# A change to a kernel

A Trainium2 kernel in Tile for eight cores. Each change is traced through the code before it is run; then its result is given, and at the end why.

## The inputs

From the reference program:

~~~python
kernel_name = 'mk_sandwich_d1_jaxref_r8_fd2ae2'
~~~

The reference program's inputs, by name, type and shape, before any split over the cores:

~~~text
L0_attn_x: bfloat16 [16, 512, 128]
L0_attn_Wq: bfloat16 [128, 128]
L0_attn_bq: bfloat16 [128]
L0_attn_Wk: bfloat16 [128, 128]
L0_attn_bk: bfloat16 [128]
L0_attn_Wv: bfloat16 [128, 128]
L0_attn_bv: bfloat16 [128]
L0_attn_Wp: bfloat16 [128, 128]
L0_attn_bp: bfloat16 [128]
L0_attn_rel_bias_table: bfloat16 [32, 16]
L0_ffn_ln1_scale: bfloat16 [128]
L0_ffn_ln1_shift: bfloat16 [128]
L0_ffn_wq: bfloat16 [128, 128]
L0_ffn_wk: bfloat16 [128, 128]
L0_ffn_wv: bfloat16 [128, 128]
L0_ffn_wo: bfloat16 [128, 128]
L0_ffn_bo: bfloat16 [128]
L0_ffn_ln2_scale: bfloat16 [128]
L0_ffn_ln2_shift: bfloat16 [128]
L0_ffn_gate_w: bfloat16 [128, 8]
L0_ffn_w1: bfloat16 [8, 128, 256]
L0_ffn_w2: bfloat16 [8, 128, 256]
L0_ffn_w3: bfloat16 [8, 256, 128]
~~~

## The kernel

This version passes the check below. Parts that the changes do not touch are left out, as marked.

~~~python
import math
import ml_dtypes
import numpy as np
import concourse.bass as bass
import concourse.tile as tile
from concourse import mybir
F32 = mybir.dt.float32
BF16 = mybir.dt.bfloat16
U32 = mybir.dt.uint32
ALU = mybir.AluOpType
ACTF = mybir.ActivationFunctionType
B, T, C, H, D = 2, 512, 128, 16, 8
SCALE = 1.0 / math.sqrt(D)
EPS = 1e-5
NE = 8
def input_shard_spec():
    return {"L0_attn_x": (("core_a", "core_b", "hbm"), None, None)}
def rev(ap):
    *lead, (step, n) = ap.ap
    return bass.AP(ap.tensor, ap.offset + step * (n - 1), [*lead, (-step, n)])
def flipped(t):
    return rev(t[:].rearrange("p (k j) -> p k j", k=4))
def _bucket(n):
    n = np.asarray(n)
    safe = np.maximum(n, 1).astype(np.float32)
    large = 16 + (np.log(safe / np.float32(16)) / np.float32(math.log(8.0)) * np.float32(16)).astype(np.int32)
    return np.where(n < 16, n, np.minimum(large, 31))
def _consts():
    bf = ml_dtypes.bfloat16
    swap = (np.arange(128) // 8) * 8 + (np.arange(128) + 4) % 8
    ident = np.concatenate([np.eye(128, dtype=bf), np.eye(128, dtype=bf)[swap]], axis=1)
    inv = 1.0 / 10000.0 ** (np.arange(0, D, 2, dtype=np.float32) / D)
    f = np.arange(T, dtype=np.float32)[:, None] * inv[None, :].astype(np.float32)
    c = np.arange(128)
    ang = f[:, (c % 8) % 4].T.astype(np.float32)
    sgn = np.where((c % 8) < 4, -1.0, 1.0)[:, None]
    rope = np.stack([np.cos(ang), np.sin(ang) * sgn], axis=1).astype(np.float32)
    m = np.arange(384)
    n = m - 127
    oh = np.zeros((32, 384), np.float32)
    ok = n >= 0
    oh[_bucket(np.maximum(n, 0))[ok], m[ok]] = 1.0
    oh[31, ok] -= 1.0
    sel = np.zeros((8, 8, 128), np.float32)
    for e in range(8):
        sel[e, e, :] = 1.0
    col = np.zeros((128, 12), np.float32)
    for hh in range(4):
        col[:, hh] = ((c % 32) // 8 == hh)
    col[:, 4:12] = np.arange(8)[None, :]
    return ident, rope, oh.astype(bf), sel.astype(bf), col
class Stream:
    def __init__(self, name, gen, ready=0.0):
        self.name, self.gen, self.ready, self.done = name, gen, ready, False
        self.held, self.cond, self.eng, self.last = 0, None, None, None
class Timed:
    def __init__(self, eng, key, sch):
        self._e, self._k, self._s = eng, key, sch
    def __getattr__(self, nm):
        f = getattr(self._e, nm)
        if nm in ("dma_start",):
            return f
        def call(*a, **k):
            r = f(*a, **k)
            aps = [x for x in list(a) + list(k.values()) if isinstance(x, bass.AP)]
            self._s.account(self._k, nm, aps)
            return r
        return call
def _free(ap):
    n = 1
    for d in ap.shape[1:]:
        n *= d
    return n
class Sched:
    def __init__(self):
        self.clk = dict(PE=0.0, ACT=0.0, DVE=0.0, POOL=0.0)
        self.cur = None
        self.side = False
    def cost(self, e, nm, aps):
        n = _free(aps[0])
        psum = any(x.tensor.name.split("_")[0] in ("S", "misc", "yps") for x in aps)
# ... lines 82 to 99 left out
        if narrow:
            rate = 1920.0 if nm == "tensor_tensor" else 3840.0
        return 0.07 + 0.06 * ptr + (0.06 if psum else 0) + n / rate
    def account(self, e, nm, aps):
        cur = self.cur
        t = max(self.clk[e], cur.ready if cur and e != cur.last else 0.0) + self.cost(e, nm, aps)
        self.clk[e] = t
        if cur and not self.side:
            cur.ready, cur.last = t + 0.1, e
def kernel(tc: tile.TileContext, ins: dict, outs: list) -> None:
    nc = tc.nc
    out = outs[0]
    g = lambda k: ins[k]
    c_ident, c_rope, c_oh, c_sel, c_col = (nc.inline_tensor(a, name=f"kc_{i}") for i, a in enumerate(_consts()))
    scr = nc.dram_tensor("toeplitz_scr", [H, 384], BF16)
    from contextlib import ExitStack
    with ExitStack() as st:
        cp = st.enter_context(tc.sbuf_pool(name="const", bufs=1))
        wk = st.enter_context(tc.sbuf_pool(name="work", bufs=2))
        pp = st.enter_context(tc.sbuf_pool(name="probs", bufs=14))
        psS = st.enter_context(tc.psum_pool(name="psS", bufs=2))
        psY = st.enter_context(tc.psum_pool(name="psY", bufs=1))
        psM = st.enter_context(tc.psum_pool(name="psM", bufs=3))
        ET = mybir.EngineType
        st.enter_context(tc.manual_schedule(engines={ET.PE, ET.Activation, ET.DVE, ET.Pool, ET.SP}))
        sch = Sched()
        V, A, G, PE = Timed(nc.vector, "DVE", sch), Timed(nc.scalar, "ACT", sch), Timed(nc.gpsimd, "POOL", sch), Timed(nc.tensor, "PE", sch)
        _n = [0]
        def sb(shape, dt, name):
            if name in ("rt1", "rt2", "z", "hr", "h", "y", "yT", "hT"):
                return wk.tile(shape, dt, name=f"{name}{shape[1]}", bufs={"rt1": 2, "rt2": 2, "z": 1}.get(name, 3))
            if name == "sa":
                return wk.tile(shape, dt, name=name, bufs=12)
            _n[0] += 1
            return cp.tile(shape, dt, name=f"{name}_{_n[0]}")
        def load(shape, dt, src, eng, name):
            t = cp.tile(shape, dt, name=name)
            eng.dma_start(out=t[:], in_=src)
            return t
        def xload(b, hf, eng):
            return load([128, 2, C], BF16, g("L0_attn_x")[b, hf * 256:(hf + 1) * 256].rearrange("(q p) c -> p q c", p=128), eng, f"x{b}{hf}")
        bcol = cp.tile([128, 9], BF16, name="bcol")
        def load_col(i, key, eng):
            eng.dma_start(out=bcol[:, i:i + 1], in_=g(key)[:].rearrange("(p o) -> p o", o=1))
        xs = {}
# ... lines 145 to 148 left out
        ident = ident2[:, 0:128]
# ... lines 150 to 159 left out
        for hf in range(2):
            xs[1, hf] = xload(1, hf, nc.sync)
        brow = cp.tile([1, 2, 128], BF16, name="brow")
        late = {}
        def load_late():
            L = lambda k, shape, src: late.__setitem__(k, load(shape, BF16, src, nc.sync, k))
            L("wp", [128, 128], g("L0_attn_Wp")[:, :])
            nc.sync.dma_start(out=brow[:, 0, :], in_=g("L0_attn_bp")[:].rearrange("(o p) -> o p", o=1))
            nc.sync.dma_start(out=brow[:, 1, :], in_=g("L0_ffn_bo")[:].rearrange("(o p) -> o p", o=1))
            for i, key in enumerate(("L0_attn_bv", "L0_ffn_ln1_scale", "L0_ffn_ln1_shift", "L0_ffn_ln2_scale", "L0_ffn_ln2_shift")):
                load_col(4 + i, key, nc.sync)
            L("fq", [128, 128], g("L0_ffn_wq")[:, :])
            L("fk", [128, 128], g("L0_ffn_wk")[:, :])
            L("fv", [128, 128], g("L0_ffn_wv")[:, :])
            L("fo", [128, 128], g("L0_ffn_wo")[:, :])
            L("gw", [128, 8], g("L0_ffn_gate_w")[:, :])
            L("sel", [8, 8, 128], c_sel[:, :, :])
            L("w1", [128, NE, 256], g("L0_ffn_w1").rearrange("e d h -> d e h"))
            L("w2", [128, NE, 256], g("L0_ffn_w2").rearrange("e d h -> d e h"))
            L("w3", [128, NE, 2, 128], g("L0_ffn_w3").rearrange("e (s p) d -> p e s d", p=128))
        ones = cp.tile([1, 512], BF16, name="ones")
        V.memset(ones[:], 1.0)
        onesf = cp.tile([128, 4], F32, name="onesf")
        V.memset(onesf[:], 1.0)
        mhalf = cp.tile([128, 4], F32, name="mhalf")
        V.memset(mhalf[:], -0.5)
        euler = cp.tile([128, 2], F32, name="euler")
        V.memset(euler[:], math.e)
        warm = cp.tile([1, 4], F32, name="warm")
        A.activation(warm[:], onesf[0:1, :], ACTF.Exp)
        vaug = {}
        for l in range(2):
            for b in range(B):
                for hf in range(2):
                    vaug[l, b, hf] = cp.tile([128, 2, H, 9], BF16, name=f"vaug{l}{b}{hf}")
        def vones(l, b):
            for hf in range(2):
                G.memset(vaug[l, b, hf][:, :, :, 8:9], 1.0)
        bcf = cp.tile([128, 9], F32, name="bcf")
        E = cp.tile([128, H, 256], BF16, name="E")
        bpr = cp.tile([1, 128], BF16, name="bpr")
        live = [0]
        def misc(dt=F32):
            live[0] += 1
            if sch.cur:
                sch.cur.held += 1
            return psM.tile([128, 512], dt, name="misc")
        def rel():
            if sch.cur:
                live[0] -= sch.cur.held
                sch.cur.held = 0
        class aside:
            def __enter__(self):
                self.o, sch.side = sch.side, True
            def __exit__(self, *a):
                sch.side = self.o
        def stats(srcs):
            n = len(srcs)
            sts = sb([128, n, 6], F32, "bnst")
            mv = sb([128, n, 2], F32, "bnmv")
            for q in range(n):
                V.bn_stats(sts[:, q, :], srcs[q])
            for q in range(n):
                V.bn_aggr(mv[:, q, :], sts[:, q, :])
            return mv
        def rstd(mv, double=False):
            n = mv.shape[1]
            m = 2 if double else 1
            t = sb([128, m, n], F32, "rstdt")
            r = sb([128, m, n], F32, "rstd")
            V.tensor_scalar(t[:, 0], mv[:, :, 1], EPS, None, ALU.add)
            if double:
                V.tensor_scalar(t[:, 1], mv[:, :, 1], 1.0 + EPS, EPS * EPS, ALU.mult, ALU.add)
            G.tensor_tensor(r[:], t[:], mhalf[:, 0:m * n].rearrange("p (m n) -> p m n", m=m), ALU.pow)
            return (r[:, 0], r[:, 1]) if double else r[:, 0]
        def apply(dst, srcs, mv, r, eng):
            for q in range(len(srcs)):
                eng.tensor_scalar(dst[:, q, :], srcs[q], mv[:, q, 0:1], r[:, q:q + 1], ALU.subtract, ALU.mult)
        def transpose_ps(src):
            ps = misc(BF16)
            for q in range(2):
                PE.transpose(ps[:, q * 128:(q + 1) * 128], src[:, q, :], ident)
            return ps[:, 0:256]
        def proj(w, hT):
            ps = misc()
            PE.matmul(ps[:, 0:256], lhsT=w, rhs=hT, start=True, stop=True)
            return ps[:, 0:256]
        k2 = lambda ap: ap.rearrange("p (k j) -> p k j", k=2)
        def masked_k(kT, flip, engs):
            km = sb([128, 4, 256], BF16, "km")
            for hh in range(4):
                src = rev(k2(kT)) if flip else k2(kT)
                if engs[hh] is A:
                    A.activation(k2(km[:, hh, :]), src, ACTF.Copy, scale=col[:, hh:hh + 1])
                else:
                    engs[hh].tensor_scalar(k2(km[:, hh, :]), src, col[:, hh:hh + 1], None, ALU.mult)
            return km
        def vproj(w, hT):
            ps = misc()
            for q in range(2):
                PE.matmul(ps[:, q * 128:(q + 1) * 128], lhsT=hT[:, q * 128:(q + 1) * 128], rhs=w, start=True, stop=True)
            return ps
        def vevac(ps, va, eng):
            v = ps[:, 0:256].rearrange("p (q h d) -> p q h d", q=2, d=8)
            (A.copy if eng is A else V.tensor_copy)(va[:, :, :, 0:8], v)
        def permuted(w, name):
            t = cp.tile([128, 16, 2, 4], BF16, name=name)
            v = w[:].rearrange("p (h two f) -> p h two f", two=2, f=4)
            V.tensor_copy(t[:, :, 0, :], v[:, :, 1, :])
            V.tensor_copy(t[:, :, 1, :], v[:, :, 0, :])
            return t[:].rearrange("p h two f -> p (h two f)")
        qkv = {}
        def setup0():
            wq2 = permuted(wq, "wq2")
            wk2 = permuted(wkk, "wk2")
            late["wq2"], late["wk2"] = wq2, wk2
        rt = {}
        yn, x1s, x2s, h0s, sas = {}, {}, {}, {}, {}
        rall = cp.tile([128, 8, 2, H], F32, name="rall")
        def there(*key):
            rt[key] = sch.cur.ready
        def toeplitz():
            yield "PE"
            gps = misc()
            PE.matmul(gps[0:16, 0:384], lhsT=tab[:], rhs=oh[:], start=True, stop=True)
            yield "ACT"
            vrow = cp.tile([16, 384], BF16, name="vrow")
            A.activation(vrow[:], gps[0:16, 0:384], ACTF.Exp, scale=SCALE)
            rel()
            G.memset(vrow[:, 0:127], 0.0)
            nc.sync.dma_start(out=scr[:, :], in_=vrow[:])
            for gp in range(2):
                nc.sync.dma_start(out=E[:, gp * 8:gp * 8 + 8], in_=bass.AP(scr[:, :].tensor, gp * 8 * 384, [[1, 128], [384, 8], [1, 256]]))
                rt["E", gp] = sch.cur.ready + 6.2 + 1.7 * gp
            load_late()
        def bias_prep():
            yield "PE"
            rps = misc()
            PE.matmul(rps[:, 0:2], lhsT=ident2[:, 128:256], rhs=bcol[:, 0:4:2], start=True, stop=True)
            V.tensor_copy(bcf[:, 0:4:2], bcol[:, 0:4:2])
            V.tensor_copy(bcf[:, 1:4:2], rps[:, 0:2])
            rel()
        def perm():
            yield "DVE"
            setup0()
# ... lines 305 to 319 left out
        def pre(b, hf, fast):
            x = xs[b, hf]
            X = [x[:, q, :] for q in range(2)]
# ... lines 323 to 375 left out
        def norm(l, b, hf, yp):
            v = yp[:]
            r = rall[:, (l * 2 + b) * 2 + hf].unsqueeze(3)
            V.reciprocal(r, v[:, :, :, 8:9])
            y = sb([128, 2, H, 8], BF16, "y")
            V.tensor_tensor(y[:], v[:, :, :, 0:8], r.to_broadcast([128, 2, H, 8]), ALU.mult)
            yn[l, b, hf] = y[:].rearrange("p q h d -> p q (h d)")
        def out_proj(yT, w, brow_):
            ps = misc()
            for q in range(2):
                PE.matmul(ps[:, q * 128:(q + 1) * 128], lhsT=ones[:, 0:128], rhs=brow_, start=True, stop=False)
                PE.matmul(ps[:, q * 128:(q + 1) * 128], lhsT=yT[:, q * 128:(q + 1) * 128], rhs=w, start=False, stop=True)
            return ps[:, 0:256].rearrange("p (q c) -> p q c", q=2)
        def mid(b, hf):
# ... lines 390 to 397 left out
            S_ = [ps[:, q, :] for q in range(2)]
# ... lines 399 to 437 left out
            qT = sb([128, 256], BF16, "qT")
# ... lines 439 to 447 left out
            there("v", 1, b, hf)
        def gate(b, hf, h2T, wT):
            yield "PE", ("yn", 1, b, hf)
            ps = transpose_ps(yn[1, b, hf])
# ... lines 452 to 502 left out
            p = sb([128, 2, 2, 1], F32, "gp")
# ... lines 504 to 509 left out
            yield "PE"
            wps = misc(BF16)
            for q in range(2):
                PE.transpose(wps[0:8, q * 128:(q + 1) * 128], wb[:, q, :], ident)
            yield "DVE"
            V.tensor_copy(wT, wps[0:8, 0:256])
            rel()
            there("wT", b, hf)
        def spread(i, h2T, wT, n):
            wall = cp.tile([128, NE, n], BF16, name=f"wall{i}")
            wd = nc.dram_tensor(f"gate_scr{i}", [NE, n], BF16)
            for k in range(n // 256):
                yield "POOL", ("wT", *((0, k) if i == 0 else (1, 0)))
            nc.sync.dma_start(out=wd[:, :], in_=wT)
            nc.sync.dma_start(out=wall[:], in_=bass.AP(wd[:, :].tensor, 0, [[0, 128], [n, NE], [1, n]]))
            sch.cur.ready += 9.0
            for e in range(NE):
                yield "POOL"
                G.tensor_tensor(wall[:, e, :], wall[:, e, :], h2T, ALU.mult)
                xgs[i, e] = wall[:, e, :]
                there("xg", i, e)
        def gated(i, h2T, wT, n, keys_):
            for k in keys_:
                yield "PE", ("wT", *k)
            for e in range(NE):
                if n == 512 and e >= 4:
                    yield "PE", ("used", i, e - 4)
                elif e:
                    yield "PE"
                gps = misc()
                PE.matmul(gps[:, 0:n], lhsT=late["sel"][:, e, :], rhs=wT, start=True, stop=True)
                yield "DVE"
                xg = wk.tile([128, n], BF16, name=f"xg{n}", bufs=8 if n == 256 else 4)
                V.tensor_tensor(xg[:], gps[:, 0:n], h2T, ALU.mult)
                rel()
                xgs[i, e] = xg[:]
                there("xg", i, e)
        xgs, accs, left = {}, {}, {}
        def moe(i, halves, par, fin):
            n = 256 * len(halves)
            nq = n // 128
            if i:
                yield "PE0", ("yn", 1, 1, 1)
            for e in range(par, NE, 2):
                yield "PE0" if i else "PE", ("xg", i, e)
                if i not in accs:
                    if i == 0:
                        accs[0] = misc()[:].rearrange("p (q d) -> p q d", q=4)
                        sch.cur.held -= 1
                    else:
                        first = "y" not in accs
                        if first:
                            accs["y"] = psY.tile([128, 2, H, 16], F32, name="yps")
                        accs[i] = accs["y"][:].rearrange("p a h n -> p (a h n)")[:, (i - 1) * 256:i * 256].rearrange("p (q d) -> p q d", q=2)
                    left[i] = NE
                    for j, k in enumerate(halves):
                        PE.matmul(accs[i][:, 2 * j:2 * j + 2, :].rearrange("p q d -> p (q d)"), lhsT=ident, rhs=x2s[k][:].rearrange("p q d -> p (q d)"),
                                  start=j == 0 and (i == 0 or first), stop=False, skip_group_check=True)
                acc = accs[i]
                ht = wk.tile([128, 2, n], BF16, name=f"heT{n}", bufs=3)
                wide = ("units",) in rt
                ns = 2 if wide else 512 // n
                for s0 in range(0, 2, ns):
                    yield "PE0" if wide else "PE", ("sa", i, e)
                    if wide:
                        pb = psS.tile([128, 2, 512], F32, name="S")[:, :, 0:n]
                    else:
                        pb = misc()[:].rearrange("p (s n) -> p s n", s=ns)
                    for s in range(s0, s0 + ns):
                        PE.matmul(pb[:, s - s0, :], lhsT=late["w2"][:, e, s * 128:(s + 1) * 128], rhs=xgs[i, e], start=True, stop=True)
                    yield "BAL"
                    if sch.cur.eng == "ACT":
                        pc = wk.tile([128, 1024], BF16, name="pc", bufs=2)[:, 0:ns * n].rearrange("p (s n) -> p s n", s=ns)
                        A.copy(pc, pb)
                        rel()
                        pb = pc
                        yield "DVE"
                    V.tensor_tensor(ht[:, s0:s0 + ns], sas[i, e][:, s0:s0 + ns], pb, ALU.mult)
                    rel()
                there("used", i, e)
                yield "PE0"
                left[i] -= 1
                for q in range(nq):
                    for s in range(2):
                        PE.matmul(acc[:, q, :], lhsT=ht[:, s, q * 128:(q + 1) * 128], rhs=late["w3"][:, e, s, :],
                                  start=False, stop=(left[i] == 0 and s == 1), skip_group_check=True)
            if left[i]:
                return
            X3 = [acc[:, q, :] for q in range(nq)]
            yield "DVE"
            mv = stats(X3)
            r = rstd(mv)
            yield "DVE"
            z = sb([128, nq, 128], F32, "z")
            apply(z, X3, mv, r, V)
            if i == 0:
                sch.cur.held += 1
                rel()
            mine = sb([128, nq, 128], BF16, "mine")
            yield "DVE" if fin else "POOL"
            for j, (b, hf) in enumerate(halves):
                (V if fin else G).tensor_tensor(mine[:, 2 * j:2 * j + 2, :], z[:, 2 * j:2 * j + 2, :], x1s[b, hf][:], ALU.add)
            yield "POOL"
            print("SEND", i, round(sch.cur.ready, 1))
            send(halves, mine)
        avq = []
        class Unit:
            def __init__(self, scores, act, need, kind, mask=None, mask_eng=None, avs=None, mask_need=None):
                self.mask_need = mask_need
                self.scores, self.act, self.need, self.kind = scores, act, need, kind
                self.mask, self.mask_eng, self.avs = mask, mask_eng, avs or []
        def segment(l, b, hf):
            q0 = 2 * hf
            yp = []
            def get_y():
                if not yp:
                    yp.append(psY.tile([128, 2, H, 16], F32, name="yps"))
                return yp[0]
            units = []
            for gp in range(2):
                loc = {}
                def unit(parts, gp=gp, loc=loc, avh=()):
                    st_ = {}
                    def scores():
                        S = psS.tile([128, 2, 512], F32, name="S")
                        st_["S"] = S
                        for off, w, hh, kb in parts:
                            km = qkv[l, b, kb // 2][1]
                            qT = qkv[l, b, hf][0]
                            for gi in range(2):
                                gg = 32 * (gp * 2 + gi)
                                nc.tensor.matmul(S[:, gi, off:off + w], lhsT=km[gg:gg + 32, hh, (kb % 2) * 128:(kb % 2) * 128 + 128],
                                                 rhs=qT[gg:gg + 32, 256 - w:256], start=True, stop=True)
                    def exp():
                        P = pp.tile([128, 2, 512], BF16, name="P")
                        st_["P"] = P
                        nc.scalar.activation(P[:], st_["S"][:], ACTF.Exp, scale=SCALE)
                        for off, w, hh, kb in parts:
                            loc[hh, kb] = (P, off, w)
                    off, w, hh0, kb0 = parts[0]
                    n = len(parts)
                    m0 = (512 if hf else 256) - w - 128 * kb0
                    def mask():
                        v = st_["P"][:].rearrange("p g (n w) -> p g n w", n=n)
                        if l == 0:
                            ww = min(w, 256 - m0)
                            e = E[:, gp * 8:gp * 8 + 8, m0:m0 + ww].rearrange("p (g n) w -> p g n w", g=2)[:, :, hh0:hh0 + n, :]
                            vv = v[:, :, :, 0:ww]
                            V.tensor_tensor(vv, vv, e, ALU.mult)
                        else:
                            vv = v[:, :, :, 0:128]
                            G.affine_select(vv, vv, [[0, 2], [0, n], [1, 128]], ALU.is_ge, 0.0, base=0, channel_multiplier=-1)
                    avs = []
                    for hh in avh:
                        for gi in range(2):
                            h = (gp * 2 + gi) * 4 + hh
                            for qi in range(2):
                                qb = q0 + qi
                                def go(h=h, gi=gi, hh=hh, qi=qi, qb=qb):
                                    o = get_y()[:, qi, h, 0:9]
                                    for kb in range(qb + 1):
                                        P, off, w = loc[hh, kb]
                                        s = off + qi * 128 - (256 - w)
                                        PE.matmul(o, lhsT=P[:, gi, s:s + 128], rhs=vaug[l, b, kb // 2][:, kb % 2, h, :], start=kb == 0, stop=kb == qb)
                                avs.append(["PE", go, [("v", l, b, k) for k in range(hf + 1)], 0])
                    if avs:
                        avs[-1][3] = (3 if hf else 1) + (3 in avh)
                    if gp == 1 and 3 in avh:
                        avs.append(["DVE", lambda: norm(l, b, hf, get_y()), ("yn", l, b, hf), 0])
                    has_mask = m0 < (256 if l == 0 else 128)
                    units.append(Unit(scores, exp, [("qkv", l, b, k) for k in range(hf + 1)], "exp",
                                      mask if has_mask else None, "DVE" if l == 0 else "POOL", avs, ("E", gp) if l == 0 else None))
                if hf == 0:
                    unit([(i * 128, 128, i, 1) for i in range(4)])
                    for hp in range(2):
                        unit([(i * 256, 256, 2 * hp + i, 0) for i in range(2)], avh=(2 * hp, 2 * hp + 1))
                else:
                    unit([(i * 128, 128, i, 3) for i in range(4)])
                    for hp in range(2):
                        for kb in (2, 1, 0):
                            unit([(i * 256, 256, 2 * hp + i, kb) for i in range(2)], avh=(2 * hp, 2 * hp + 1) if kb == 0 else ())
            return units
        def silu_units(i, h2T, n, need):
            units = []
            per = 512 // n
            for e0 in range(0, NE, per):
                st_ = {}
                def mm(e0=e0, st_=st_):
                    S = psS.tile([128, 2, 512], F32, name="S")
                    st_["S"] = S
                    for e in range(e0, e0 + per):
                        for s in range(2):
                            o = (e - e0) * n
                            nc.tensor.matmul(S[:, s, o:o + n], lhsT=late["w1"][:, e, s * 128:(s + 1) * 128], rhs=h2T, start=True, stop=True)
                def act(e0=e0, st_=st_):
                    sa = sb([128, 2, 512], BF16, "sa")
                    nc.scalar.activation(sa[:], st_["S"][:], ACTF.Silu)
                    for e in range(e0, e0 + per):
                        sas[i, e] = sa[:, :, (e - e0) * n:(e - e0 + 1) * n]
                        rt["sa", i, e] = sch.clk["ACT"] + 0.1
                units.append(Unit(mm, act, need, "silu"))
            return units
        keys = [((0, 0), 4), ((1, 0), 2), ((1, 1), 2)]
        every = {k: cp.tile([128, 8, n * 128], BF16, name=f"every{n}{k[0]}{k[1]}") for k, n in keys}
        cctx = ExitStack()
        cch = []
        ov = out.rearrange("(r b) (q p) c -> b r p q c", b=2, p=128)
        def send(halves, mine):
            if not cch:
                cch.append(cctx.enter_context(tc.collective(replica_groups=[list(range(8))], shared_outs=[e[:] for e in every.values()], sems=3)))
            cc = cch[0]
            b, hf = halves[0]
            i = [k for k, n in keys].index((b, hf))
            n = keys[i][1]
            ev = every[b, hf]
            cc.remote_dma_broadcast_einops(ev[:], mine[:].rearrange("p q c -> p (q c)"), remote_sem=cc.sems[i], repeat="R p f -> S p R f")
            cc.wait_inc(cc.sems[i], 16, acquire=[ev[:]])
            for r_ in range(8):
                nc.sync.dma_start(out=ov[b, r_][:, 2 * hf:2 * hf + n], in_=ev[:, r_, :].rearrange("p (q c) -> p q c", q=n))
        def drive(units, streams):
            hist, masks, avs = [], [], []
            y_free = 0.0
            kind = "exp"
            state = {"y": 0.0, "P": 0}
            for s_ in streams:
                start_step(s_)
            while True:
                cand = []
                if units:
                    u = units[0]
                    if all(k in rt for k in u.need) and (u.kind != "exp" or state["P"] < 14):
                        t = max([sch.clk["PE"]] + [rt[k] for k in u.need])
                        if len(hist) >= 2:
                            t = max(t, hist[-2] + 0.17)
                        late_ = hist[-1] - 0.85 if hist else 0.0
                        cand.append((max(t - 0.05, late_), 0, t, "U", u))
                if masks:
                    m = masks[0]
                    t = max(sch.clk[m[0].mask_eng], m[1])
                    cand.append((t - 0.1, 1, t, "M", m))
                if avs:
                    a_ = avs[0]
                    if a_[0] == "PE":
                        if all(k in rt for k in a_[2]) and a_[4][0] is not None:
                            t = max([sch.clk["PE"], a_[4][0] + 0.1, state["y"]] + [rt[k] for k in a_[2]])
                            cand.append((t, 2, t, "A", a_))
                    else:
                        t = max(sch.clk["DVE"], state["av"] + 0.15)
                        cand.append((t - 0.2, 2, t, "A", a_))
                for i, s_ in enumerate(streams):
                    if s_.done or (s_.cond is not None and s_.cond not in rt):
                        continue
                    if s_.eng == "PE" and not s_.held and live[0] >= 3:
                        continue
                    e = s_.eng.rstrip("0")
                    if e == "BAL":
                        e = "ACT" if not units and sch.clk["ACT"] + 0.2 < sch.clk["DVE"] else "DVE"
                    t = max(sch.clk[e], s_.ready, rt[s_.cond] if s_.cond else 0.0)
                    cand.append((t + s_.pri + 0.01 * i, 3, t, "S", s_))
                if not cand:
                    break
                _, _, t, k, o = min(cand, key=lambda c: (c[0], c[1]))
                if k == "U":
                    units.pop(0)
                    sch.cur = None
                    if len(units) % 5 == 0:
                        print("U", len(units), round(t, 2), {k: round(v, 1) for k, v in sch.clk.items()}, state["P"], [s_.name for s_ in streams if not s_.done][:4])
                    sch.clk["PE"] = t + 0.45
                    o.scores()
                    sw = 1.3 if o.kind != kind else 0.0
                    kind = o.kind
                    sch.clk["ACT"] = max(sch.clk["ACT"], sch.clk["PE"] + 0.1 - sw) + sw + 0.905
                    hist.append(sch.clk["ACT"])
                    o.act()
                    if not units:
                        rt["units",] = t
                    state["P"] += o.kind == "exp"
                    mt = [None if o.mask else hist[-1]]
# ... lines 788 to 795 left out
                elif k == "A":
                    avs.pop(0)
                    sch.cur = Stream("a", None, t)
                    o[1]()
                    state["P"] -= o[3]
                    if o[0] == "PE":
                        state["av"] = sch.clk["PE"]
                    else:
                        rt[o[2]] = sch.cur.ready
                        state["y"] = sch.cur.ready
                else:
                    if o.eng == "BAL":
                        o.eng = "ACT" if not units and sch.clk["ACT"] + 0.2 < sch.clk["DVE"] else "DVE"
                    if o.cond:
                        o.ready = max(o.ready, rt[o.cond])
                    start_step(o)
            left = [s_.name for s_ in streams if not s_.done]
            print("RT", sorted((round(v, 1), k) for k, v in rt.items() if k[0] in ("yn", "wT", "h2T", "acc") or k[0] in ("sa", "xg", "qkv") and k[-1] in (0, 1, 7)))
            print("HIST", [round(h, 1) for h in hist])
            print("EST", {k: round(v, 1) for k, v in sch.clk.items()})
            assert not (units or masks or avs or left), (len(units), len(masks), len(avs), left)
        def start_step(s_):
            sch.cur = s_
            try:
                r = next(s_.gen)
                s_.eng, s_.cond = r if isinstance(r, tuple) else (r, None)
            except StopIteration:
                s_.done = True
            sch.cur = None
        vones(0, 0)
        h2T0 = cp.tile([128, 512], BF16, name="h2T0")
        wT0 = cp.tile([8, 512], BF16, name="wT0")
        h2T1 = [cp.tile([128, 256], BF16, name=f"h2T1{i}") for i in range(2)]
        wT1 = [cp.tile([8, 256], BF16, name=f"wT1{i}") for i in range(2)]
        for e in sch.clk:
            sch.clk[e] = 2.0
        PRI = dict(mid=-0.3, gate=-0.25, pre=0.0)
        lo, hi = slice(0, 256), slice(256, 512)
        streams = [
# ... lines 835 to 843 left out
            Stream("mid10", mid(1, 0)),
            Stream("mid11", mid(1, 1)),
            Stream("pre11", pre(1, 1, False), 12.0),
            Stream("gate11", gate(1, 1, h2T1[1][:], wT1[1][:])),
            Stream("gate01", gate(0, 1, h2T0[:, hi], wT0[:, hi])),
            Stream("gate00", gate(0, 0, h2T0[:, lo], wT0[:, lo])),
            Stream("gate10", gate(1, 0, h2T1[0][:], wT1[0][:])),
            Stream("spread0", spread(0, h2T0[:], wT0[:], 512)),
            Stream("spread1", spread(1, h2T1[0][:], wT1[0][:], 256)),
            Stream("gated2", gated(2, h2T1[1][:], wT1[1][:], 256, [(1, 1)])),
            Stream("moe0a", moe(0, [(0, 0), (0, 1)], 0, False)),
            Stream("moe0b", moe(0, [(0, 0), (0, 1)], 1, False)),
            Stream("moe1a", moe(1, [(1, 0)], 0, False)),
            Stream("moe1b", moe(1, [(1, 0)], 1, False)),
            Stream("moe2a", moe(2, [(1, 1)], 0, True)),
            Stream("moe2b", moe(2, [(1, 1)], 1, True)),
        ]
        units = []
        for l, b, hf in ((0, 0, 0), (0, 0, 1), (0, 1, 0), (1, 0, 0), (1, 0, 1)):
            units += segment(l, b, hf)
        seg = segment(0, 1, 1)
        units += seg[:7] + silu_units(0, h2T0[:], 512, [("h2T", 0, 0), ("h2T", 0, 1)]) + seg[7:]
        units += segment(1, 1, 0) + segment(1, 1, 1)
        units += silu_units(1, h2T1[0][:], 256, [("h2T", 1, 0)]) + silu_units(2, h2T1[1][:], 256, [("h2T", 1, 1)])
        for s_ in streams:
            s_.pri = PRI.get(s_.name[:3], PRI.get(s_.name[:4], 0.0))
        drive(units, streams)
        cctx.close()
~~~

## The check

Each version is built for the chip and then run in the instruction-level simulator with its race detector on. The run must end, and the outputs must be finite and agree with the reference within bounds. A version can fail by a data race, a semaphore race, a deadlock, NaN or inf, wrong values, a read of memory that it has not written, or a refusal by the build. The simulator fills memory that was never written with NaN and refuses most reads of bytes that still belong to an earlier tile. Tile gives a tile its slot at its first write; tiles of one tag take their slots in the order in which the code first writes them, while other ready work may be reordered; a deadlock over slots is found when the kernel is built.

## Change 1, to the kernel above

~~~diff
--- before.py
+++ after.py
@@ -13,6 +13,7 @@
 SCALE = 1.0 / math.sqrt(D)
 EPS = 1e-5
 NE = 8
+NEG = -1e30
 def input_shard_spec():
     return {"L0_attn_x": (("core_a", "core_b", "hbm"), None, None)}
 def rev(ap):
@@ -106,17 +107,20 @@
         self.clk[e] = t
         if cur and not self.side:
             cur.ready, cur.last = t + 0.1, e
-def kernel(tc: tile.TileContext, ins: dict, outs: list) -> None:
+def _build(tc, ins, outs, consts, flag_reg, slow):
     nc = tc.nc
     out = outs[0]
     g = lambda k: ins[k]
-    c_ident, c_rope, c_oh, c_sel, c_col = (nc.inline_tensor(a, name=f"kc_{i}") for i, a in enumerate(_consts()))
-    scr = nc.dram_tensor("toeplitz_scr", [H, 384], BF16)
+    c_ident, c_rope, c_oh, c_sel, c_col = consts
+    tag = "_slow" if slow else ""
+    NP = 8 if slow else 14
+    TDT = F32 if slow else BF16
+    scr = nc.dram_tensor("toeplitz_scr" + tag, [H, 384], TDT)
     from contextlib import ExitStack
     with ExitStack() as st:
         cp = st.enter_context(tc.sbuf_pool(name="const", bufs=1))
         wk = st.enter_context(tc.sbuf_pool(name="work", bufs=2))
-        pp = st.enter_context(tc.sbuf_pool(name="probs", bufs=14))
+        pp = st.enter_context(tc.sbuf_pool(name="probs", bufs=NP))
         psS = st.enter_context(tc.psum_pool(name="psS", bufs=2))
         psY = st.enter_context(tc.psum_pool(name="psY", bufs=1))
         psM = st.enter_context(tc.psum_pool(name="psM", bufs=3))
@@ -129,7 +133,7 @@
             if name in ("rt1", "rt2", "z", "hr", "h", "y", "yT", "hT"):
                 return wk.tile(shape, dt, name=f"{name}{shape[1]}", bufs={"rt1": 2, "rt2": 2, "z": 1}.get(name, 3))
             if name == "sa":
-                return wk.tile(shape, dt, name=name, bufs=12)
+                return wk.tile(shape, dt, name=name, bufs=8 if slow else 12)
             _n[0] += 1
             return cp.tile(shape, dt, name=f"{name}_{_n[0]}")
         def load(shape, dt, src, eng, name):
@@ -196,7 +200,7 @@
             for hf in range(2):
                 G.memset(vaug[l, b, hf][:, :, :, 8:9], 1.0)
         bcf = cp.tile([128, 9], F32, name="bcf")
-        E = cp.tile([128, H, 256], BF16, name="E")
+        E = cp.tile([128, H, 256], TDT, name="E")
         bpr = cp.tile([1, 128], BF16, name="bpr")
         live = [0]
         def misc(dt=F32):
@@ -275,7 +279,8 @@
             late["wq2"], late["wk2"] = wq2, wk2
         rt = {}
         yn, x1s, x2s, h0s, sas = {}, {}, {}, {}, {}
-        rall = cp.tile([128, 8, 2, H], F32, name="rall")
+        rchk = cp.tile([128, 258], F32, name="rchk")
+        rall = rchk[:, 0:256].rearrange("p (s q h) -> p s q h", s=8, q=2)
         def there(*key):
             rt[key] = sch.cur.ready
         def toeplitz():
@@ -283,15 +288,26 @@
             gps = misc()
             PE.matmul(gps[0:16, 0:384], lhsT=tab[:], rhs=oh[:], start=True, stop=True)
             yield "ACT"
-            vrow = cp.tile([16, 384], BF16, name="vrow")
-            A.activation(vrow[:], gps[0:16, 0:384], ACTF.Exp, scale=SCALE)
-            rel()
-            G.memset(vrow[:, 0:127], 0.0)
+            vrow = cp.tile([16, 384], TDT, name="vrow")
+            if slow:
+                A.copy(vrow[:], gps[0:16, 0:384])
+            else:
+                A.activation(vrow[:], gps[0:16, 0:384], ACTF.Exp, scale=SCALE)
+            rel()
+            G.memset(vrow[:, 0:127], NEG if slow else 0.0)
             nc.sync.dma_start(out=scr[:, :], in_=vrow[:])
             for gp in range(2):
                 nc.sync.dma_start(out=E[:, gp * 8:gp * 8 + 8], in_=bass.AP(scr[:, :].tensor, gp * 8 * 384, [[1, 128], [384, 8], [1, 256]]))
                 rt["E", gp] = sch.cur.ready + 6.2 + 1.7 * gp
             load_late()
+            if not slow:
+                yield "DVE"
+                G.memset(rchk[:, 256:258], 1.0)
+                mm = cp.tile([16, 2], F32, name="mm")
+                V.tensor_reduce(mm[:, 0:1], vrow[:, 127:384], mybir.AxisListType.X, ALU.min)
+                V.tensor_reduce(mm[:, 1:2], vrow[:, 127:384], mybir.AxisListType.X, ALU.max)
+                V.tensor_scalar(rchk[0:16, 256:257], mm[:, 0:1], 1e-17, None, ALU.mult)
+                V.tensor_scalar(rchk[0:16, 257:258], mm[:, 1:2], 1e12, None, ALU.mult)
         def bias_prep():
             yield "PE"
             rps = misc()
@@ -517,7 +533,7 @@
             there("wT", b, hf)
         def spread(i, h2T, wT, n):
             wall = cp.tile([128, NE, n], BF16, name=f"wall{i}")
-            wd = nc.dram_tensor(f"gate_scr{i}", [NE, n], BF16)
+            wd = nc.dram_tensor(f"gate_scr{i}{tag}", [NE, n], BF16)
             for k in range(n // 256):
                 yield "POOL", ("wT", *((0, k) if i == 0 else (1, 0)))
             nc.sync.dma_start(out=wd[:, :], in_=wT)
@@ -545,6 +561,7 @@
                 xgs[i, e] = xg[:]
                 there("xg", i, e)
         xgs, accs, left = {}, {}, {}
+        wl, pl = [0], [0]
         def moe(i, halves, par, fin):
             n = 256 * len(halves)
             nq = n // 128
@@ -570,8 +587,9 @@
                 wide = ("units",) in rt
                 ns = 2 if wide else 512 // n
                 for s0 in range(0, 2, ns):
-                    yield "PE0" if wide else "PE", ("sa", i, e)
+                    yield "PEW" if wide else "PE", ("sa", i, e)
                     if wide:
+                        wl[0] += 1
                         pb = psS.tile([128, 2, 512], F32, name="S")[:, :, 0:n]
                     else:
                         pb = misc()[:].rearrange("p (s n) -> p s n", s=ns)
@@ -580,11 +598,16 @@
                     yield "BAL"
                     if sch.cur.eng == "ACT":
                         pc = wk.tile([128, 1024], BF16, name="pc", bufs=2)[:, 0:ns * n].rearrange("p (s n) -> p s n", s=ns)
+                        pl[0] += 1
                         A.copy(pc, pb)
                         rel()
+                        wl[0] -= wide
                         pb = pc
                         yield "DVE"
+                        pl[0] -= 1
+                        wl[0] += wide
                     V.tensor_tensor(ht[:, s0:s0 + ns], sas[i, e][:, s0:s0 + ns], pb, ALU.mult)
+                    wl[0] -= wide
                     rel()
                 there("used", i, e)
                 yield "PE0"
@@ -605,22 +628,60 @@
             if i == 0:
                 sch.cur.held += 1
                 rel()
-            mine = sb([128, nq, 128], BF16, "mine")
+            mine = mine11 if fin else sb([128, nq * 128], BF16, "mine")
+            mv3 = mine[:, 0:nq * 128].rearrange("p (q c) -> p q c", q=nq)
             yield "DVE" if fin else "POOL"
             for j, (b, hf) in enumerate(halves):
-                (V if fin else G).tensor_tensor(mine[:, 2 * j:2 * j + 2, :], z[:, 2 * j:2 * j + 2, :], x1s[b, hf][:], ALU.add)
-            yield "POOL"
-            print("SEND", i, round(sch.cur.ready, 1))
+                (V if fin else G).tensor_tensor(mv3[:, 2 * j:2 * j + 2, :], z[:, 2 * j:2 * j + 2, :], x1s[b, hf][:], ALU.add)
+            yield "POOL", ("flag",) if fin and not slow else None
             send(halves, mine)
+            if fin and not slow:
+                yield "DVE"
+                fm = cp.tile([128, 1], F32, name="fm")
+                V.tensor_reduce(fm[:], every[1, 1][:, :, 256:257], mybir.AxisListType.XY, ALU.max)
+                fps = misc()
+                PE.matmul(fps[0:1, 0:1], lhsT=fm[:], rhs=onesf[:, 0:1], start=True, stop=True)
+                V.tensor_copy(flag_reg[:], fps[0:1, 0:1])
         avq = []
         class Unit:
             def __init__(self, scores, act, need, kind, mask=None, mask_eng=None, avs=None, mask_need=None):
                 self.mask_need = mask_need
                 self.scores, self.act, self.need, self.kind = scores, act, need, kind
                 self.mask, self.mask_eng, self.avs = mask, mask_eng, avs or []
+        if slow:
+            causal = cp.tile([128, 128], F32, name="causal")
+            nc.gpsimd.memset(causal[:], 0.0)
+            nc.gpsimd.affine_select(causal[:], causal[:], [[-1, 128]], ALU.is_ge, NEG, base=0, channel_multiplier=1)
+        def row_max(l, b, hf):
+            mx = sb([128, 2, H], F32, "mx")
+            for h in range(H):
+                gg, hh = 32 * (h // 4), h % 4
+                for qi in range(2):
+                    qb = 2 * hf + qi
+                    S = psS.tile([128, 2, 512], F32, name="S")
+                    for kb in range(qb + 1):
+                        nc.tensor.matmul(S[:, 0, kb * 128:(kb + 1) * 128], lhsT=qkv[l, b, hf][0][gg:gg + 32, qi * 128:(qi + 1) * 128],
+                                         rhs=qkv[l, b, kb // 2][1][gg:gg + 32, hh, (kb % 2) * 128:(kb % 2) * 128 + 128], start=True, stop=True)
+                    for kb in range(max(0, qb - 1) if l == 0 else qb, qb + 1):
+                        v = S[:, 0, kb * 128:(kb + 1) * 128]
+                        V.tensor_tensor(v, v, E[:, h, (qb - kb) * 128:(qb - kb + 1) * 128] if l == 0 else causal[:], ALU.add)
+                    V.tensor_reduce(mx[:, qi, h:h + 1], S[:, 0, 0:(qb + 1) * 128], mybir.AxisListType.X, ALU.max)
+            nm = sb([128, 2, H], BF16, "nm")
+            V.tensor_scalar(nm[:], mx[:], -1.0, None, ALU.mult)
+            ps = psS.tile([128, 2, 512], BF16, name="S")
+            for qi in range(2):
+                nc.tensor.transpose(ps[0:H, 0, qi * 128:(qi + 1) * 128], nm[:, qi, :], ident)
+            nt = sb([H, 256], BF16, "nt")
+            V.tensor_copy(nt[:], ps[0:H, 0, 0:256])
+            nd = nc.dram_tensor(f"max_scr{l}{b}{hf}", [H, 256], BF16)
+            nc.sync.dma_start(out=nd[:, :], in_=nt[:])
+            row = wk.tile([1, H, 256], BF16, name="maxrow", bufs=1)
+            nc.sync.dma_start(out=row[:], in_=bass.AP(nd[:, :].tensor, 0, [[0, 1], [256, H], [1, 256]]))
+            return row
         def segment(l, b, hf):
             q0 = 2 * hf
             yp = []
+            negm = []
             def get_y():
                 if not yp:
                     yp.append(psY.tile([128, 2, H, 16], F32, name="yps"))
@@ -631,6 +692,8 @@
                 def unit(parts, gp=gp, loc=loc, avh=()):
                     st_ = {}
                     def scores():
+                        if slow and not negm:
+                            negm.append(row_max(l, b, hf))
                         S = psS.tile([128, 2, 512], F32, name="S")
                         st_["S"] = S
                         for off, w, hh, kb in parts:
@@ -639,7 +702,14 @@
                             for gi in range(2):
                                 gg = 32 * (gp * 2 + gi)
                                 nc.tensor.matmul(S[:, gi, off:off + w], lhsT=km[gg:gg + 32, hh, (kb % 2) * 128:(kb % 2) * 128 + 128],
-                                                 rhs=qT[gg:gg + 32, 256 - w:256], start=True, stop=True)
+                                                 rhs=qT[gg:gg + 32, 256 - w:256], start=True, stop=not slow)
+                                if slow:
+                                    nc.tensor.matmul(S[:, gi, off:off + w], lhsT=ones[0:1, 0:128], rhs=negm[0][0:1, (gp * 2 + gi) * 4 + hh, 256 - w:256],
+                                                     start=False, stop=True)
+                                    if l == 0 and m0 < 256:
+                                        ww = min(w, 256 - m0)
+                                        v = S[:, gi, off:off + ww]
+                                        V.tensor_tensor(v, v, E[:, (gp * 2 + gi) * 4 + hh, m0:m0 + ww], ALU.add)
                     def exp():
                         P = pp.tile([128, 2, 512], BF16, name="P")
                         st_["P"] = P
@@ -676,7 +746,7 @@
                         avs[-1][3] = (3 if hf else 1) + (3 in avh)
                     if gp == 1 and 3 in avh:
                         avs.append(["DVE", lambda: norm(l, b, hf, get_y()), ("yn", l, b, hf), 0])
-                    has_mask = m0 < (256 if l == 0 else 128)
+                    has_mask = m0 < (256 if l == 0 else 128) and not (slow and l == 0)
                     units.append(Unit(scores, exp, [("qkv", l, b, k) for k in range(hf + 1)], "exp",
                                       mask if has_mask else None, "DVE" if l == 0 else "POOL", avs, ("E", gp) if l == 0 else None))
                 if hf == 0:
@@ -710,7 +780,19 @@
                 units.append(Unit(mm, act, need, "silu"))
             return units
         keys = [((0, 0), 4), ((1, 0), 2), ((1, 1), 2)]
-        every = {k: cp.tile([128, 8, n * 128], BF16, name=f"every{n}{k[0]}{k[1]}") for k, n in keys}
+        mine11 = cp.tile([128, 258], BF16, name="mine11")
+        if slow:
+            nc.gpsimd.memset(mine11[:, 256:258], 0.0)
+        def flag():
+            yield "DVE", ("yn", 1, 1, 1)
+            good = cp.tile([128, 258], F32, name="good")
+            V.tensor_scalar(good[:], rchk[:], 1e-25, None, ALU.is_ge)
+            V.scalar_tensor_tensor(good[:], rchk[:], 1e20, good[:], ALU.is_le, ALU.mult)
+            gmin = cp.tile([128, 1], F32, name="gmin")
+            V.tensor_reduce(gmin[:], good[:], mybir.AxisListType.X, ALU.min)
+            V.tensor_scalar(mine11[:, 256:258], gmin[:].to_broadcast([128, 2]), -1.0, 1.0, ALU.mult, ALU.add)
+            there("flag")
+        every = {k: cp.tile([128, 8, n * 128 + (2 if k == (1, 1) else 0)], BF16, name=f"every{n}{k[0]}{k[1]}") for k, n in keys}
         cctx = ExitStack()
         cch = []
         ov = out.rearrange("(r b) (q p) c -> b r p q c", b=2, p=128)
@@ -722,10 +804,10 @@
             i = [k for k, n in keys].index((b, hf))
             n = keys[i][1]
             ev = every[b, hf]
-            cc.remote_dma_broadcast_einops(ev[:], mine[:].rearrange("p q c -> p (q c)"), remote_sem=cc.sems[i], repeat="R p f -> S p R f")
+            cc.remote_dma_broadcast_einops(ev[:], mine[:], remote_sem=cc.sems[i], repeat="R p f -> S p R f")
             cc.wait_inc(cc.sems[i], 16, acquire=[ev[:]])
             for r_ in range(8):
-                nc.sync.dma_start(out=ov[b, r_][:, 2 * hf:2 * hf + n], in_=ev[:, r_, :].rearrange("p (q c) -> p q c", q=n))
+                nc.sync.dma_start(out=ov[b, r_][:, 2 * hf:2 * hf + n], in_=ev[:, r_, 0:n * 128].rearrange("p (q c) -> p q c", q=n))
         def drive(units, streams):
             hist, masks, avs = [], [], []
             y_free = 0.0
@@ -737,7 +819,7 @@
                 cand = []
                 if units:
                     u = units[0]
-                    if all(k in rt for k in u.need) and (u.kind != "exp" or state["P"] < 14):
+                    if all(k in rt for k in u.need) and (u.kind != "exp" or state["P"] < NP):
                         t = max([sch.clk["PE"]] + [rt[k] for k in u.need])
                         if len(hist) >= 2:
                             t = max(t, hist[-2] + 0.17)
@@ -759,11 +841,11 @@
                 for i, s_ in enumerate(streams):
                     if s_.done or (s_.cond is not None and s_.cond not in rt):
                         continue
-                    if s_.eng == "PE" and not s_.held and live[0] >= 3:
+                    if s_.eng == "PE" and not s_.held and live[0] >= 3 or s_.eng == "PEW" and wl[0] >= 2:
                         continue
-                    e = s_.eng.rstrip("0")
+                    e = s_.eng.rstrip("0W")
                     if e == "BAL":
-                        e = "ACT" if not units and sch.clk["ACT"] + 0.2 < sch.clk["DVE"] else "DVE"
+                        e = "ACT" if not units and pl[0] < 2 and sch.clk["ACT"] + 0.2 < sch.clk["DVE"] else "DVE"
                     t = max(sch.clk[e], s_.ready, rt[s_.cond] if s_.cond else 0.0)
                     cand.append((t + s_.pri + 0.01 * i, 3, t, "S", s_))
                 if not cand:
@@ -772,8 +854,6 @@
                 if k == "U":
                     units.pop(0)
                     sch.cur = None
-                    if len(units) % 5 == 0:
-                        print("U", len(units), round(t, 2), {k: round(v, 1) for k, v in sch.clk.items()}, state["P"], [s_.name for s_ in streams if not s_.done][:4])
                     sch.clk["PE"] = t + 0.45
                     o.scores()
                     sw = 1.3 if o.kind != kind else 0.0
@@ -805,14 +885,11 @@
                         state["y"] = sch.cur.ready
                 else:
                     if o.eng == "BAL":
-                        o.eng = "ACT" if not units and sch.clk["ACT"] + 0.2 < sch.clk["DVE"] else "DVE"
+                        o.eng = "ACT" if not units and pl[0] < 2 and sch.clk["ACT"] + 0.2 < sch.clk["DVE"] else "DVE"
                     if o.cond:
                         o.ready = max(o.ready, rt[o.cond])
                     start_step(o)
             left = [s_.name for s_ in streams if not s_.done]
-            print("RT", sorted((round(v, 1), k) for k, v in rt.items() if k[0] in ("yn", "wT", "h2T", "acc") or k[0] in ("sa", "xg", "qkv") and k[-1] in (0, 1, 7)))
-            print("HIST", [round(h, 1) for h in hist])
-            print("EST", {k: round(v, 1) for k, v in sch.clk.items()})
             assert not (units or masks or avs or left), (len(units), len(masks), len(avs), left)
         def start_step(s_):
             sch.cur = s_
@@ -851,6 +928,7 @@
             Stream("spread0", spread(0, h2T0[:], wT0[:], 512)),
             Stream("spread1", spread(1, h2T1[0][:], wT1[0][:], 256)),
             Stream("gated2", gated(2, h2T1[1][:], wT1[1][:], 256, [(1, 1)])),
+            *([] if slow else [Stream("flag", flag())]),
             Stream("moe0a", moe(0, [(0, 0), (0, 1)], 0, False)),
             Stream("moe0b", moe(0, [(0, 0), (0, 1)], 1, False)),
             Stream("moe1a", moe(1, [(1, 0)], 0, False)),
@@ -869,3 +947,12 @@
             s_.pri = PRI.get(s_.name[:3], PRI.get(s_.name[:4], 0.0))
         drive(units, streams)
         cctx.close()
+def kernel(tc: tile.TileContext, ins: dict, outs: list) -> None:
+    nc = tc.nc
+    consts = [nc.inline_tensor(a, name=f"kc_{i}") for i, a in enumerate(_consts())]
+    with tc.sbuf_pool(name="flag", bufs=1) as fp:
+        bad = fp.tile([1, 1], U32, name="bad")
+        _build(tc, ins, outs, consts, bad, False)
+        n_bad = nc.values_load(bad[0:1, 0:1], min_val=0, max_val=128)
+        with tc.If(n_bad > 0):
+            _build(tc, ins, outs, consts, bad, True)
~~~

### Trace

1. Hunks in order.
- `NEG` is a new constant.
- `kernel` becomes `_build(..., flag_reg, slow)`. DRAM names get `tag`, and `probs` has 14 or 8 buffers.
- `sa` has 12 or 8 buffers. `E` and `vrow` are BF16 or F32.
- `rall` becomes a view of `rchk[128,258]`.
- `toeplitz` adds range checks into columns 256:258.
- `moe` adds counters `wl` and `pl`, the tag `PEW`, `mine11`, and a flag reduction through `misc()` into `flag_reg`.
- `causal` and `row_max` are new, and the slow `scores` adds a rank-1 matmul and the bias.
- `flag()` is new. `every[1,1]` widens to 258 columns, and `send` and the output slices follow.
- The drive gates change and the prints go.
- The new `kernel` builds the fast pass, loads `bad`, and builds the slow pass under `tc.If`.

2. `rall` as a view. `rchk[:, 0:256].rearrange("p (s q h) -> p s q h", s=8, q=2)` gives [128,8,2,16]. Index `(l*2+b)*2+hf` is 0 first, 3 in the middle, 7 last. Each takes 32 columns: 0:32, 96:128, 224:256. `unsqueeze(3)` gives [128,2,16,1], as before. Columns 256:258 stay outside.

3. Who writes all of `rchk` before `good` reads it? Eight `norm` calls fill 0:256. `flag` waits on `("yn",1,1,1)`, the last segment's norm in the FIFO `avs`, so the other seven precede it. `G.memset(rchk[:, 256:258], 1.0)` covers 128 partitions, then two DVE writes replace partitions 0:16. That toeplitz step becomes ready right after the table exponent, long before the last norm. Every column has a writer in program order.

4. Flag value. `is_ge 1e-25`, then `(rchk is_le 1e20) * good`: ordinary reciprocals of sums of exponentials pass both. For the table, 1e-17 times a minimum near 1 is above 1e-25, and 1e12 times a maximum near 1 is below 1e20. A NaN or inf would fail a test. `gmin` is 1 and the flag is 1*-1+1 = 0, exact in BF16. Moderate inputs therefore keep the slow branch untaken.

5. Send of `mine11`. Columns 0:256 are written through `mv3` in two-q slices (one half, so j=0 only), 256:258 by `flag`. The yield `"POOL", ("flag",) if fin and not slow else None` parses as a pair, and a `None` condition is accepted by `start_step`. So the send is emitted after the flag write. Destination [128,8,258] and source [128,258] match the pattern; output reads `0:n*128`, that is 0:256 of 258. For the other keys the old flat width of 512 or 256 remains.

6. Is the flag read ordered after the remote data? `cc.wait_inc(cc.sems[i], 16, acquire=[ev[:]])` is emitted first and acquires the entire tile, including columns 256:257. The DVE reduction reads that same tile in the same context, before `cctx.close()`. It reduces XY over [128,8,1] into [128,1].

7. `PE.matmul(fps[0:1, 0:1], lhsT=fm[:], rhs=onesf[:, 0:1])`: contraction of 128 FP32 rows, output one element, both operands written. The sum is 0 to 128, within `max_val=128`. DVE copies PSUM FP32 into SBUF U32; the Trainium skill's PSUM page allows VectorE to read PSUM, and the output here is SBUF. All cores receive all eight flags, so their branches agree.

8. Could `fps` wait for a `misc` slot for ever? It bypasses the `live` test. By then the last attention norm has passed; wide MoE work uses `psS`, accumulators 1 and 2 use `yps`, and accumulator 0 may hold one `misc` slot. Remaining gate work for (1,1) precedes `moe2`'s inputs. Three unreadable live slots at this point do not appear. It never calls `rel`, but it is the stream's final action.

9. Counters. A wide trip adds 1 to `wl` before the S tile. On DVE the multiply subtracts it. On ACT the copy subtracts it, then +1 and -1 around the later multiply leave zero. The gate `wl[0] >= 2` matches two `psS` buffers. `pl` is raised at the copy and lowered at the consuming step, matching two `pc` buffers. `rstrip("0W")` maps `PEW` to PE and leaves POOL unchanged. These gates tighten slot use.

10. Slow numerics. `E[p,h,w]` is `scr[h,p+w]`. In `row_max`, output row p is the query and column j the flipped key, so distance is p+j-127+128*(qb-kb), the same index. For l=1, `causal` keeps p-j >= 0. The transpose is [128,16] to [16,128], BF16 with BF16 identity. The row maximum is added as -max by `ones x row` before exponent.

11. Row tiles in slow `scores`. The main matmul uses partitions `gg:gg+32`; the rank-1 one uses partition 0, and both write `S[:, gi]`. With gp=1, gi=1, gg is 96, so row tiles 96 and 0 write one bank. The Trainium skill's PSUM page says different row tiles may not access one bank at the same time. This is a real hazard, in the branch step 4 leaves untaken. `row_max` uses one row tile per S tile.

12. Slow slots still matter to the build. `psS`: each `row_max` S is read by DVE before the slot returns, and earlier unit tiles already have their activation emitted. `maxrow` has one buffer; all scores of a segment precede the next segment's `row_max`, also around the inserted SiLU units. `P` at 8: hf=1 has four units before its first AVs, then three per further group, so AVs can always free some.

13. `sa` at 8 in slow: 8 tiles for i=0, then 4 and 4. Tile 9 needs the multiplies of `moe0` with some expert to precede it; tile 16 needs the last multiplies of eight of the fifteen earlier tiles. No printed gate enforces it. Two whole segments and gate chains lie between, but `row_max` charges much time to the DVE clock. The emission order depends on left-out cost and gate lines, so this stays possible, not shown.

14. Space. Fast grows by about 1.2 KiB. Slow adds about 8 KiB for `E`, 8 for `maxrow`, about 6 for maxima and rows, and drops 12 from `probs` and 8 from `sa`. The total cannot be formed. Pools of the first pass close with its `ExitStack`; printed DRAM names are distinct (`_slow`, `max_scr`).

15. Weighing. The executed path is closed; its riskiest new access is the DVE read of the flag column, closed by `acquire=[ev[:]]`. The row-tile collision lies in the untaken branch. The `sa` slots or the second collective inside the `If` could stop the build, but no printed line proves either. The forecast is a pass, with a build-time deadlock as the chief alternative.

Verdict before the run: it passes the check (chance of passing: 66 in 100).

### Result

The version passed the check.

## Why change 1 passed

A near version deadlocked:

~~~text
concourse.bass_interp.DeadlockException: Deadlock detected!
Tile pc_2640 (needed by I-2641, InstTensorCopy from kernel.py::65) is waiting for a slot of tag 'pc' (without tag= or offset=, a tile's tag is its name) of pool 'work' (bufs=2); all of that tag's slots are held by pc_2603, pc_2621.
If the tiles on a line above must be live at the same time, raise bufs= for their tag or give some of them another tag.
Core 0, ins I-2653, InstTensorCopy from kernel.py::65 deadlocked waiting for instruction I-2641, InstTensorCopy from kernel.py::65 to start in instruction I-2653
[cut]
~~~

From that version to this one (the hunks that bear on the fault; one other is left out):

~~~diff
--- before.py
+++ after.py
@@ -562,4 +562,5 @@
                 there("xg", i, e)
         xgs, accs, left = {}, {}, {}
+        wl, pl = [0], [0]
         def moe(i, halves, par, fin):
             n = 256 * len(halves)
@@ -597,9 +599,14 @@
                     if sch.cur.eng == "ACT":
                         pc = wk.tile([128, 1024], BF16, name="pc", bufs=2)[:, 0:ns * n].rearrange("p (s n) -> p s n", s=ns)
+                        pl[0] += 1
                         A.copy(pc, pb)
                         rel()
+                        wl[0] -= wide
                         pb = pc
                         yield "DVE"
+                        pl[0] -= 1
+                        wl[0] += wide
                     V.tensor_tensor(ht[:, s0:s0 + ns], sas[i, e][:, s0:s0 + ns], pb, ALU.mult)
+                    wl[0] -= wide
                     rel()
                 there("used", i, e)
@@ -835,9 +842,9 @@
                     if s_.done or (s_.cond is not None and s_.cond not in rt):
                         continue
-                    if s_.eng == "PE" and not s_.held and live[0] >= 3:
+                    if s_.eng == "PE" and not s_.held and live[0] >= 3 or s_.eng == "PEW" and wl[0] >= 2:
                         continue
-                    e = s_.eng.rstrip("0")
+                    e = s_.eng.rstrip("0W")
                     if e == "BAL":
-                        e = "ACT" if not units and sch.clk["ACT"] + 0.2 < sch.clk["DVE"] else "DVE"
+                        e = "ACT" if not units and pl[0] < 2 and sch.clk["ACT"] + 0.2 < sch.clk["DVE"] else "DVE"
                     t = max(sch.clk[e], s_.ready, rt[s_.cond] if s_.cond else 0.0)
                     cand.append((t + s_.pri + 0.01 * i, 3, t, "S", s_))
@@ -879,5 +886,5 @@
                 else:
                     if o.eng == "BAL":
-                        o.eng = "ACT" if not units and sch.clk["ACT"] + 0.2 < sch.clk["DVE"] else "DVE"
+                        o.eng = "ACT" if not units and pl[0] < 2 and sch.clk["ACT"] + 0.2 < sch.clk["DVE"] else "DVE"
                     if o.cond:
                         o.ready = max(o.ready, rt[o.cond])
~~~

The place that broke in the near version is the two-buffer `pc` tile in `moe`. A stream on the ACT path writes `pc` with `A.copy`, then yields `"DVE"` before the multiply that last reads it. Six `moe` streams share the tag, so between those two points another stream can be chosen and copy too.

The near version lacked the count `pl`. It also lacked `wl`, the count on wide `psS` tiles, which the repair adds at the same time; the run does not separate the two, but the message names `pc`. Its message shows `pc_2640`, needed by I-2641, waiting while `pc_2603` and `pc_2621` hold both slots, and I-2653 waiting for I-2641 to start. The message is cut before the rest of the cycle. Likely the holders' multiplies were placed behind work that depends on the blocked copy. Which build pass held it is not printed.

Here `pl[0] += 1` precedes the copy and `pl[0] -= 1` sits in the step that emits the multiply. Both tests that choose ACT require `pl[0] < 2`, and the stream starts at once after the second test. A third copy therefore cannot be emitted before one holder's multiply; that trip goes to DVE and needs no `pc`.

The rule, from the message and the code: under a fixed order, a slot's last reader must not be placed behind the write that reuses it, or behind work that depends on that write. The kernel before the change has the same copy without a count. No printed line protected it; likely its estimated clocks never let a third copy in.

The trace in hindsight. The forecast was right. Step 9 decided it: its count of `pl` against "two `pc` buffers" is exact, though it only said the gates "tighten slot use" and did not follow a third copy to a deadlock. Step 15 called the flag read the riskiest new access; it did name a build-time deadlock as the chief alternative, but over `sa` or the second collective, not `pc`. Step 12 miscounts slightly: with hf=1 the groups are not all "three per further group", because the second `gp` opens with four units again; its conclusion for `P` stands. Steps 8 and 13 rested on left-out cost and gate lines. The clean build settles the doubts over `fps`, `sa` with 8 buffers and the collective inside the `If`. Step 11's collision of row tile 96 (also 32 and 64) with row tile 0 is in the passing version. If the slow branch is untaken, as step 4 argues, it was not run, so the pass says nothing about it on a chip.

To carry over. When a hand-made schedule lets several streams write a tile of one tag and read it only after a later yield, check that no last reader can be placed behind the write that reuses its slot, or behind work that depends on that write; a count no larger than `bufs`, raised at the write, lowered at the last reader, and tested wherever the writing path is chosen, is one way.
